# A change to a kernel

A Trainium2 kernel in raw Bass. Each change is traced through the code before it is run; then its result is given, and at the end why.

## The inputs

The reference program's inputs, by name, type and shape:

~~~text
x: float32 [2, 256, 512]
ctx_1024: float32 [2, 512, 128]
mask_SxS2_ff0: float32 [256, 512]
L0_attn_q_weight: float32 [512, 512]
L0_attn_q_scale: float32 [512]
L0_attn_k_weight: float32 [128, 512]
L0_attn_k_scale: float32 [128]
L0_attn_v_weight: float32 [128, 512]
L0_attn_v_scale: float32 [128]
L0_attn_o_weight: float32 [512, 512]
L0_attn_o_scale: float32 [512]
L0_ffn_qweight: int32 [8, 512, 16]
L0_ffn_lut4: float32 [512, 16]
L0_ffn_lut8: float32 [512, 256]
L0_ffn_bias: float32 [512]
~~~

## The kernel

This version passes the check below. Parts that the changes do not touch are left out, as marked.

~~~python
import itertools
import math
from contextlib import ExitStack
import concourse.bass as bass
from concourse import mybir
F32 = mybir.dt.float32
BF16 = mybir.dt.bfloat16
I32 = mybir.dt.int32
U8 = mybir.dt.uint8
ALU = mybir.AluOpType
ACT = mybir.ActivationFunctionType
AX = mybir.AxisListType
P = 128
B, S, D = 2, 256, 512
T2 = 512
H, G, HD = 32, 8, 16
R = H // G
N = B * S
NT = N // P
DT = D // P
QT = S // P
KV = G * HD
VW = 32
Q_PART = (0, 0, 1, 1, 0, 2)
K_PART = (0, 1, 0, 1, 2, 0)
SLOTS = len(Q_PART)
KR = SLOTS * HD
MX_PARTS = 3
KRM = KR + MX_PARTS
MX_ROWS = MX_PARTS * R
HT = P // HD
EPS = 1e-5
LOWEST = -3.4e38
HUGE = 1e6
SAFE = 1e30
LUT = 16
PLANES = 4
EARLY = 2
LEAVES = 6
BITS = 32
WORDS = D // BITS
UNITS = 2 * B * G
SM_RING = 3
MX_RING = 4
L1 = B * G
ROWS_AHEAD = 2
SCORES_AHEAD = 3
SCORES_FIRST = 2
PT_RING = 3
T_RING = 2
A_RING = 3
Q_SENDS = ((0, 0, 1), (0, 1, 2), (0, 2, 4), (1, 0, 2), (1, 2, 4))
Q_FIRST = 3
SPREAD = (((0, 1, 2, 7, 8, 9, 14), (3, 4, 5, 10, 11, 12, 16)),
          ((1, 2, 3, 15, 17, 19, 27), (7, 8, 9, 21, 23, 25, 29)))
STEPS = (4, 3)
MORE_STEPS = ((G + 1, (0, 5, 6, 6, 6, 3, 0, 0, 0, 0)),
              (2 * G + 1, (0, 0, 0, 9, 0, 0, 0, 0)),
              (3 * G + 1, (0, 0, 0, 0, 0, 0, 0, 0)))
LAG = {"norm_x2": 0, "keep_x1": 0, "project_a": 0, "project_o": 0, "ffn": 0, "turn_x1": 0, "second_x1": 0, "third_x1": 0, "turn_o": 0, "turn_x2": 0, "turn_w": 0}
X1_PARTS = ("turn_x1", "second_x1", "third_x1")
Q_STEPS = 11
FIRST_LEAF = 7
POOL_UNITS = range(FIRST_LEAF, L1 - 2)
POOL_LEAVES = 2 * len(POOL_UNITS)
CLAMP = 2.0 ** 125
WARM = (28, 28)
C_COLS = 256
def layer(u):
    return u // (B * G)
def batch(u):
    return u // G % B
def group(u):
    return u % G
def key_tiles(u):
    return (T2 if layer(u) else S) // P
def first_chunk(u):
    return sum(key_tiles(v) for v in range(u))
def fills(u):
    return R * QT if layer(u) else R
def row_block(u, i):
    return i % R * QT + i // R
def first_fill(u):
    return sum(fills(v) for v in range(u))
def head_rows(g):
    return slice(g * R % HT, g * R % HT + R)
def upcoming(u):
    if u == 0:
        return [(v, i) for v in range(SCORES_FIRST, SCORES_AHEAD + 1) for i in range(fills(v))]
    if u + SCORES_AHEAD < L1:
        return [(u + SCORES_AHEAD, i) for i in range(fills(u + SCORES_AHEAD))]
    if L1 <= u + 2 < UNITS:
        return [(u + 2, i) for i in range(fills(u + 2))]
    return []
def root_scales():
    scales_ = [1.0]
    for _ in range(3):
        scales_.append(-math.copysign((abs(scales_[-1]) / 2) ** (1 / 3), scales_[-1]))
    return scales_[:0:-1]
ROOT_SCALES = root_scales()
ROOT_GUESS = 0x5EF9DFC0 - (1 << 31)
def table_plan():
    steps, fills_, free_at, merges = [], [], [(i, 0) for i in range(LEAVES)], 0
# ... lines 104 to 118 left out
def table_pace():
    steps, leaves = table_plan()
# ... lines 121 to 126 left out
        at = (u + 2, R * QT - 1 if k else R * QT - 3)
# ... lines 128 to 143 left out
            done += 1
    assert done == len(merges)
    for (u, k), (_, _, _, freed) in zip(slots, leaves):
        assert not freed or began[freed] < first_chunk(u) + k
    return pace, fill_pace, clamp_pace
def kernel_body(nc, x_tok, x_T, wq_T, wkv_T, wo_T, scales_in, v_scale, o_scale,
                ctx, ctx_T, mask, qweight, lut4, bias, out):
    SIDE = {c: [] for c in range(2 * first_chunk(UNITS) + 2)}
    def side_at(c, what, t, half=1):
        SIDE[2 * c + half].append((what, t))
    for b in range(B):
        for n, t in enumerate(range(b * QT, (b + 1) * QT)):
            at = 2 * first_chunk(G * (b + 1) + 1)
            for slot, what in zip(SPREAD[b][n], ("turn_o", "project_a", "project_o") + X1_PARTS + ("keep_x1",)):
                side_at((at + slot) // 2, what, t, slot % 2)
            at = first_chunk(B * G + G * (b + 1) + 1) if b < B - 1 else first_chunk(UNITS)
            late = b < B - 1
            side_at(at, "norm_x2", t)
            side_at(at + (5 + 2 * n) * late, "turn_x2", t)
            side_at(at + (16 + 2 * n) * late, "ffn", t)
    LAST = 2 * first_chunk(UNITS) + 1
    SIDE[LAST].sort(key=lambda s: ("norm_x2", "turn_x2", "ffn").index(s[0]))
    for o in range(DT):
        side_at(first_chunk(3 * G + 4) + o, "turn_w", o)
    EXTRA = {first_chunk(first) + n: count for first, counts in MORE_STEPS for n, count in enumerate(counts)}
    STEPS_LOW, FILLS_LOW = table_plan()
    PACE, FILL_PACE, CLAMP_PACE = table_pace()
    order = [s for c in sorted(SIDE) for s in SIDE[c] if s[0] not in ("norm_x2", "project_a", "keep_x1")]
    PS_USE = {what: n for n, what in enumerate(order)}
    with ExitStack() as stack:
        def sb(name, shape, dt=F32):
            return stack.enter_context(nc.sbuf_tensor(name, shape, dt))
        def sem(name):
            return stack.enter_context(nc.semaphore(name))
        ident = sb("ident", [P, P])
        ones = sb("ones", [P, P])
        xT = sb("xT", [P, DT, N])
        wqT = sb("wqT", [P, DT, D])
        wkvT = sb("wkvT", [P, DT, 2 * KV])
        woT = sb("woT", [P, DT, D])
        x = sb("x", [P, NT, D])
        O = sb("O", [P, NT, D])
        QA = sb("QA", [P, B, HT, DT, S], BF16)
# ... lines 187 to 190 left out
        SM = sb("SM", [P, SM_RING, R * QT, T2])
# ... lines 192 to 200 left out
        clamp_high = sb("clamp_high", [P, DT, LUT // 2])
        clamp_low = sb("clamp_low", [P, DT, LUT // 2])
        clamp_scale = sb("clamp_scale", [P, DT, LUT // 2])
        clamp_bias = sb("clamp_bias", [P, DT, LUT // 2])
        planes = sb("planes", [P, DT, PLANES, WORDS], I32)
        scl = sb("scl", [P, DT + 1])
        wsum = sb("wsum", [P, DT + 1])
        biasb = sb("biasb", [P, D])
        oT = sb("oT", [P, DT, P])
        tmp2 = sb("tmp2", [P, D])
        parts = sb("parts", [P, 3, DT, S], BF16)
        minus = sb("minus", [P, P], BF16)
        tmp = sb("tmp", [P, D])
        bound = sb("bound", [P, 4])
        fits = sb("fits", [P, 2], I32)
        limit = sb("limit", [P, 4])
        guard_tmp = sb("guard_tmp", [P, 2, P])
        stats = sb("stats", [P, QT, 6])
        mv = sb("mv", [P, QT, 2])
        var = sb("var", [P, QT])
        root = sb("root", [P, 3, QT])
        def free(slot, start, size):
            return SM[:, slot].rearrange("p a t -> p (a t)")[:, start:start + size]
        wq_raw = free(0, 0, DT * D).rearrange("p (i o) -> p i o", i=DT)
        wkv_raw = free(0, DT * D, DT * 2 * KV).rearrange("p (i o) -> p i o", i=DT)
        abs_q = free(0, DT * (D + 2 * KV), D)
        abs_kv = free(0, DT * (D + 2 * KV) + D, 2 * KV)
        wo_raw = free(1, 0, DT * D).rearrange("p (i o) -> p i o", i=DT)
        cT = free(1, DT * D, B * T2)
        cN = free(1, DT * D + B * T2, B * T2)
        qf = (free(2, 0, DT * S).rearrange("p (o n) -> p o n", o=DT), SM[:, 2, DT:2 * DT, S:T2])
        kf = free(2, 2 * T2, N)
        abs_o = SM[:, 2, DT + 1:DT + 1 + D // S, 0:S]
        sv = free(2, 3 * T2, KV)
        identb = free(2, 3 * T2 + KV, P // 2).bitcast(BF16)
        mxb = free(2, 3 * T2 + KV + P // 2, QT * P).bitcast(BF16).rearrange("p (a q n) -> p a q n", a=2, q=QT)
        so = tmp[:]
        B_COL = 8
        q_parts = [flat[:, 0:3 * DT * S].rearrange("p (s o n) -> p s o n", s=3, o=DT)
# ... lines 240 to 243 left out
        OT = wkvT[:, 0, :]
        x2T = wkvT[:, 1:3, :].rearrange("p a (b n) -> p (a b) n", n=P)
        w_low = xT
        def place(n, o):
            return w_low[:, o] if n < 0 else wqT[:, n] if n < DT else leaf[:, n - DT]
        def x1_part(what, t):
            return parts[:, X1_PARTS.index(what), :, t % QT * P:(t % QT + 1) * P]
        def by_dim(row):
            return row.rearrange("p (o d h) -> p o h d", o=DT, d=HD)
        def inputs(row):
            return row.rearrange("p (w k b) -> p w k b", w=WORDS, k=4)
        w_lowT = wqT
        PT = stack.enter_context(nc.psum_tensor("PT", [P, T_RING, 512], F32))
        PA = stack.enter_context(nc.psum_tensor("PA", [P, A_RING, 512], F32))
        PO = stack.enter_context(nc.psum_tensor("PO", [P, 512], F32))
        maxima_rows = [PO[VW * j:VW * j + MX_PARTS, S:2 * S].bitcast(BF16).rearrange("p (r n) -> p r n", r=2) for j in range(2)]
        PM = stack.enter_context(nc.psum_tensor("PM", [P, 512], F32))
        PS = stack.enter_context(nc.psum_tensor("PS", [P, 512], F32))
        def q_psum(b, o):
            bank = PS[:] if (b, o // 2) == (1, 0) else PT[:, 0 if b else o // 2, :]
            return bank[:, (o % 2) * S:(o % 2 + 1) * S]
        LAST_BANKS = {("turn_x2", NT - 1): PA[:, 0], ("ffn", NT - 2): PA[:, 1], ("ffn", NT - 1): PT[:, 0]}
        def ps_bank(what, t):
            return LAST_BANKS.get((what, t), PS[:])
        ld_planes = sem("ld_planes")
        ld_x = sem("ld_x")
        ld_wq = sem("ld_wq")
        ld_wkv = sem("ld_wkv")
        ld_scales = sem("ld_scales")
        ld_wo = sem("ld_wo")
        ld_xn = sem("ld_xn")
        ld_ctx = sem("ld_ctx")
        ld_mask = sem("ld_mask")
        ld_lut = sem("ld_lut")
        const_ready = sem("const_ready")
        pool_own = sem("pool_own")
        dve_own = sem("dve_own")
        guarded = sem("guarded")
        act_own = sem("act_own")
        masks_ready = sem("masks_ready")
        clamps = sem("clamps")
# ... lines 285 to 305 left out
        a_full = sem("a_full")
        sm_ready = sem("sm_ready")
        sub_done = sem("sub_done")
        t_full = sem("t_full")
        exp_done = sem("exp_done")
        pv_done = sem("pv_done")
        po_free = sem("po_free")
        pm_full = sem("pm_full")
        pm_free = sem("pm_free")
        ps_full = sem("ps_full")
        ps_free = sem("ps_free")
        x1_ready = sem("x1_ready")
        x1_kept = sem("x1_kept")
        x2_ready = sem("x2_ready")
        qa2_first = [sem(f"qa2_first{b}") for b in range(B)]
        qa2_rest = [sem(f"qa2_rest{b}") for b in range(B)]
        y_ready = sem("y_ready")
        y_sent = sem("y_sent")
        block = stack.enter_context(nc.Block())
        def dma_tile(eng, dst, src, s):
            eng.dma_start(dst, src).then_inc(s, 16)
        @block.sync
        def _(sp):
            dma_tile(sp, wkv_raw, wkv_T.rearrange("(t p) n -> p t n", p=P), ld_wkv)
            dma_tile(sp, xT[:], x_T.rearrange("(t p) n -> p t n", p=P), ld_x)
            dma_tile(sp, wq_raw, wq_T.rearrange("(t p) n -> p t n", p=P), ld_wq)
            dma_tile(sp, cT, ctx_T, ld_ctx)
            dma_tile(sp, cN.rearrange("p (t d) -> p t d", d=KV), ctx.rearrange("(t p) d -> p t d", p=P), ld_ctx)
            dma_tile(sp, wo_raw, wo_T.rearrange("(t p) n -> p t n", p=P), ld_wo)
            dma_tile(sp, lut[:], lut4, ld_lut)
            dma_tile(sp, biasb[:], bias.rearrange("(a o) -> a o", a=1).broadcast_to([P, D]), ld_lut)
            def send_k(ka, source, ready):
                for s in range(SLOTS):
                    dma_tile(sp, ka[s * HD:(s + 1) * HD, :, :], source[:, K_PART[s]], ready)
            def send_q(n):
                b, o0, o1 = Q_SENDS[n]
                sp.wait_ge(q_split, 2 + n)
                for s in range(SLOTS):
                    dma_tile(sp, QA[s * HD:(s + 1) * HD, b, :, o0:o1, :], q_parts[b][:, Q_PART[s], o0:o1, :], qa_ready[n])
            sp.wait_ge(q_split, 1)
            send_k(KA1, k_parts, ka1_ready)
# ... lines 347 to 353 left out
            dma_tile(sp, maskq[:], mask.rearrange("(t p) k -> p t k", p=P), ld_mask)
            def rows_of_x1(b, o0, o1, ready):
                for s in range(SLOTS):
                    dma_tile(sp, QA[s * HD:(s + 1) * HD, b, :, o0:o1, :], parts[:, Q_PART[s], o0:o1, :], ready)
            for b in range(B):
                sp.wait_ge(ps_free, PS_USE[(X1_PARTS[-1], QT * (b + 1) - 1)] + 1)
                sp.wait_ge(a_full, first_fill(G * (b + 1)))
                sp.wait_ge(t_full, 2 * first_chunk(G * (b + 1)))
                rows_of_x1(b, 0, EARLY * R * HD // P, qa2_first[b])
                rows_of_x1(b, EARLY * R * HD // P, DT, qa2_rest[b])
            for t in range(NT):
                sp.wait_ge(y_ready, t + 1)
                dma_tile(sp, out[t * P:(t + 1) * P, :], O[:, t, :], y_sent)
            sp.wait_ge(y_sent, 16 * NT)
        @block.gpsimd
        def _(pool):
            own = [0]
            def link(ins):
                own[0] += 1
                ins.then_inc(pool_own, 1)
                pool.wait_ge(pool_own, own[0])
            nc.gpsimd.memset(ones[:], 1.0)
# ... lines 376 to 378 left out
            link(nc.gpsimd.memset(V1[:], 0.0))
            nc.gpsimd.memset(V1[:, :, :, HD:HD + 1], 1.0).then_inc(const_ready, 1)
            pool.wait_ge(const_ready, 2)
            nc.gpsimd.memset(KA1[KR:KRM], -1.0).then_inc(const_ready, 1)
            pool.wait_ge(const_ready, 3)
            link(nc.gpsimd.memset(mxb, 0.0))
            nc.gpsimd.tensor_copy(identb, ident[:]).then_inc(const_ready, 1)
            nc.gpsimd.tensor_scalar(minus[:], ident[:], -(HD ** 0.5), None, ALU.mult).then_inc(const_ready, 1)
            def split_maxima(u):
                pool.wait_ge(sm_ready, first_fill(u + 1))
                if u >= 2:
                    pool.wait_ge(rows_full, u - 1)
                split_ = [mxb[:, u % 2, :, s * R:(s + 1) * R].rearrange("p q r -> p r q") for s in range(MX_PARTS)]
                whole = mx[:, u % MX_RING, :].rearrange("p (r q) -> p r q", q=QT)
                left = mx_left[:].rearrange("p (r q) -> p r q", q=QT)
                link(nc.gpsimd.tensor_copy(split_[0], whole))
                link(nc.gpsimd.tensor_tensor(left, whole, split_[0], ALU.subtract))
                link(nc.gpsimd.tensor_copy(split_[1], left))
                nc.gpsimd.tensor_tensor(split_[2], left, split_[1], ALU.subtract).then_inc(mx_split, 1)
            def split_context():
# ... lines 399 to 401 left out
                nc.gpsimd.tensor_tensor(abs_o, wo_raw[:, 0].rearrange("p (a o) -> p a o", o=S),
                                        wo_raw[:, 1].rearrange("p (a o) -> p a o", o=S), ALU.add).then_inc(wo_sums, 1)
                yield
                pool.wait_ge(ld_ctx, 32)
                pool.wait_ge(abs_ready, 2)
                pool.wait_ge(signs, 2)
                for n in range(0, B * T2, C_COLS):
# ... lines 409 to 412 left out
                    link(nc.gpsimd.tensor_copy(c_parts[:, 1, cols], cT[:, cols]))
                    nc.gpsimd.tensor_tensor(c_parts[:, 2, cols], cT[:, cols], c_parts[:, 1, cols], ALU.subtract).then_inc(c_split, 1)
                    yield
                pool.wait_ge(ka1_ready, 16 * SLOTS)
                link(nc.gpsimd.memset(V2[:], 0.0))
                yield
                link(nc.gpsimd.memset(V2[:, :, :, HD:HD + 1], 1.0))
                nc.gpsimd.tensor_copy(V2[:, :, :, 0:HD], cN.rearrange("p (t g d) -> p t g d", g=G, d=HD)).then_inc(v2_ready, 1)
                yield
                pool.wait_ge(signs, 3)
                pool.wait_ge(scales, 4)
                for i in range(DT):
                    nc.gpsimd.tensor_tensor(woT[:, i, :], woT[:, i, :], so, ALU.mult).then_inc(wo_scaled, 1)
                    yield
            def clamp(o, n, where, merges_before):
# ... lines 428 to 440 left out
                nc.gpsimd.tensor_scalar(row, row, clamp_high[:, o, n:n + 1], clamp_low[:, o, n:n + 1],
                                        ALU.min, ALU.max).then_inc(leaf_ready, 1)
            clamped = [0]
            leaves_left = iter(FILLS_LOW)
            def shift(u):
                for i in range(R * QT):
                    pool.wait_ge(sm_ready, first_fill(u) + i + 1)
                    n = row_block(u, i)
                    row = SM[:, u % SM_RING, n, :]
                    nc.gpsimd.tensor_scalar(row, row, -1.0, mx[:, u % MX_RING, n:n + 1], ALU.mult, ALU.add).then_inc(sub_done, 1)
                    for _ in range(CLAMP_PACE.get((u, i), 0)):
                        clamp(*next(leaves_left))
# ... lines 453 to 465 left out
        def _(act):
            own = [0]
            def link(ins):
                own[0] += 1
                ins.then_inc(act_own, 1)
                act.wait_ge(act_own, own[0])
            dma_tile(act, planes[:], qweight[:, :, 0:PLANES, :], ld_planes)
# ... lines 473 to 481 left out
            nc.scalar.activation(k_parts[:, 0], PA[:, 0, :], ACT.Copy, scale=wsum[:, 4:5])
            nc.scalar.activation(kf, PA[:, 0, :], ACT.Copy, scale=wsum[:, 4:5]).then_inc(q_out, 1)
            act.wait_ge(scales, 2)
            for b in range(B):
# ... lines 486 to 494 left out
            def exps(u, k):
                c = first_chunk(u) + k
                if c >= PT_RING:
                    act.wait_ge(pv_done, c - PT_RING + 1)
                for j in range(2):
                    act.wait_ge(t_full, 2 * c + j + 1)
                    nc.scalar.activation(PTs[:, c % PT_RING, j * 512:(j + 1) * 512], PT[:, (2 * c + j) % T_RING, :],
                                         ACT.Exp, scale=-1.0 if layer(u) else 1.0).then_inc(exp_done, 1)
                    if j == 0:
                        for what, t in SIDE[2 * c]:
                            side(what, t)
            def rows(u):
                act.wait_ge(rows_full, u + 1)
                b, g = batch(u), group(u)
                heads = head_rows(g)
                for j in range(2):
                    nc.scalar.activation(QA[KR:KRM, b, heads.start + 2 * j:heads.start + 2 * j + 2, g * R // HT, :], maxima_rows[j],
                                         ACT.Copy).then_inc(rows_out, 1)
            def unload(u):
                act.wait_ge(pv_done, first_chunk(u + 1))
                if u >= 1:
                    act.wait_ge(pm_full, u)
                nc.scalar.activation(OT, PO[:, 0:S], ACT.Copy).then_inc(po_free, 1)
            def side(what, t):
                if what == "keep_x1":
                    act.wait_ge(x1_ready, t + 1)
                    nc.scalar.activation(x[:, t].rearrange("p (o h d) -> p o h d", o=DT, d=HD), by_dim(O[:, t]), ACT.Copy).then_inc(x1_kept, 1)
                if what not in ("turn_o", "turn_x2", "turn_w") + X1_PARTS:
                    return
                act.wait_ge(ps_full, PS_USE[(what, t)] + 1)
                turned = ps_bank(what, t).rearrange("p (o n) -> p o n", o=DT)
                if what in ("turn_o", "turn_x2"):
                    nc.scalar.activation(oT2[t % 2], turned, ACT.Copy).then_inc(ps_free, 1)
                if what in X1_PARTS:
                    if what == "turn_x1" and t >= QT:
                        act.wait_ge(qa2_first[t // QT - 1], 16 * SLOTS)
                        act.wait_ge(qa2_rest[t // QT - 1], 16 * SLOTS)
                    nc.scalar.activation(x1_part(what, t), turned, ACT.Copy, scale=HD ** -0.5).then_inc(ps_free, 1)
                if what == "turn_w":
                    nc.scalar.activation(w_lowT[:, :, t * P:(t + 1) * P], turned, ACT.Copy).then_inc(ps_free, 1)
            def fill(o, n, where, merges_before):
                if merges_before:
                    act.wait_ge(merged, merges_before)
                nc.scalar.activation(inputs(place(where, o)), bit[:, o, 0], ACT.Identity, scale=clamp_scale[:, o, n:n + 1],
                                     bias=clamp_bias[:, o, n:n + 1]).then_inc(leaf_signed, 1)
# ... lines 540 to 559 left out
        def _(dve):
            own = [0]
            def link(ins):
                own[0] += 1
                ins.then_inc(dve_own, 1)
                dve.wait_ge(dve_own, own[0])
            def step(ins):
                own[0] += 1
                ins.then_inc(dve_own, 1)
                value = own[0]
                yield
                dve.wait_ge(dve_own, value)
# ... lines 572 to 582 left out
            vec.tensor_reduce(bound[:, 3:4], scl[:], AX.X, ALU.add, apply_absolute_value=True)
            vec.tensor_reduce(bound[:, 1:2], abs_q, AX.X, ALU.add).then_inc(abs_ready, 1)
            def scale(total, given, extra, out_):
                link(vec.tensor_scalar(out_, total, 1.0 / D, 1e-8, ALU.mult, ALU.max))
                return vec.scalar_tensor_tensor(out=out_, in0=out_, scalar=extra, in1=given, op0=ALU.mult, op1=ALU.mult)
            dve.wait_ge(sums_ready, 1)
            scale(PM[:, DT:DT + 1], scl[:, 4:5], 1.0, wsum[:, 4:5]).then_inc(scales, 1)
            dve.wait_ge(sums_ready, 2)
            scale(PM[:, 0:DT], scl[:, 0:4], HD ** -0.5, wsum[:, 0:4]).then_inc(scales, 1)
            def split(src, dst, done):
                yield from step(vec.tensor_tensor(src, src, dst[0], ALU.subtract))
                yield from step(vec.tensor_copy(dst[1], src))
                yield vec.tensor_tensor(dst[2], src, dst[1], ALU.subtract).then_inc(done, 1)
            guards = [0]
            def guard(flag, infinity, *rows, firsts=()):
                def step(ins):
                    guards[0] += 1
                    ins.then_inc(guarded, 1)
                    dve.wait_ge(guarded, guards[0])
                before = guards[0]
# ... lines 603 to 619 left out
            def columns(rows):
                return [rows[:, o, n:n + P] for o in range(rows.shape[1]) for n in range(0, rows.shape[2], P)]
            def finish(steps):
                for _ in steps:
                    pass
            def split_q(n):
                b, o0, o1 = Q_SENDS[n]
                dve.wait_ge(q_out, 1 + b * DT + o1)
                guard(qkv_fits, HUGE * HD ** -0.5, *columns(qf[b][:, o0:o1]), firsts=columns(q_parts[b][:, 0, o0:o1]))
                return split(qf[b][:, o0:o1], [q_parts[b][:, s, o0:o1] for s in range(3)], q_split)
# ... lines 630 to 649 left out
            for t in range(NT):
                vec.tensor_tensor(V1[:, t, :, 0:HD], PO[:, t * KV:(t + 1) * KV].rearrange("p (g d) -> p g d", g=G),
                                  sv.rearrange("p (g d) -> p g d", g=G), ALU.mult).then_inc(v_out, 1)
            dve.wait_ge(v_out, NT)
            guard(qkv_fits, HUGE, *[V1[:, t, :, 0:HD] for t in range(NT)])
            def output_scales():
                dve.wait_ge(sums_ready, 3)
                link(scale(PS[:], vo_scales[:, KV:KV + D], 1.0, so))
                link(vec.tensor_reduce(all_s, so, AX.X, ALU.add, apply_absolute_value=True))
                link(vec.tensor_scalar(all_s, all_s, 1.0, float(D), ALU.add, ALU.mult))
                link(vec.tensor_tensor(most, most, all_s, ALU.mult))
                vec.tensor_scalar(fits[:, 1:2], most, SAFE, None, ALU.is_lt).then_inc(scales, 2)
                dve.wait_ge(scales, 4)
                dve.reg_load(o_fits, fits[0:1, 1:2])
            def weights():
# ... lines 665 to 667 left out
                for b in range(8):
                    ins = vec.tensor_scalar(masks[:, :, :, :, b], planes[:], b, 0x01010101,
                                            ALU.logical_shift_right, ALU.bitwise_and)
                    if b == 7:
                        ins.then_inc(masks_ready, 1)
                    if b % 2:
                        yield
# ... lines 675 to 681 left out
                link(vec.tensor_scalar(clamp_bias[:], clamp_bias[:], -2.0 * CLAMP, CLAMP, ALU.mult, ALU.add))
                vec.tensor_scalar(clamp_scale[:], clamp_bias[:], -2.0, None, ALU.mult).then_inc(clamps, 1)
                yield
                dve.wait_ge(clamps, 1)
# ... lines 686 to 696 left out
            def maxima(u, i):
# ... lines 698 to 701 left out
                if layer(u):
                    if u >= L1 + SM_RING:
                        dve.wait_ge(t_full, 2 * first_chunk(u - SM_RING + 1))
                    if u == L1 and i == 0:
                        dve.wait_ge(ld_mask, 16)
# ... lines 707 to 712 left out
                    vec.tensor_tensor_reduce(SM[:, u % SM_RING, n, :], PA[:, f % A_RING, :], maskq[:, n % QT, :], 1.0, LOWEST,
                                             ALU.add, ALU.max, mx[:, u % MX_RING, n:n + 1]).then_inc(sm_ready, 1)
                    tick()
                else:
                    vec.tensor_reduce(mx[:, u % MX_RING, QT * i:QT * (i + 1)], PA[:, f % A_RING, :].rearrange("p (q k) -> p q k", q=QT),
                                      AX.X, ALU.max).then_inc(sm_ready, 1)
                    tick()
                    tick()
            def normalise(u):
                if u == 0:
                    for n in range(Q_FIRST):
                        dve.wait_ge(qa_ready[n], 16 * SLOTS)
                if u >= L1 and group(u) == 0:
                    dve.wait_ge(x1_kept, QT * (batch(u) + 1))
                dve.wait_ge(pm_full, u + 1)
                pm = PM[:, 0:QT * P].rearrange("p (q r v) -> p q r v", q=QT, r=R)
                ready = step(vec.reciprocal(rsum[:], pm[:, :, :, HD:HD + 1]))
                next(ready)
                tick()
                next(ready, None)
                t = batch(u) * QT
                vec.tensor_tensor(
                    O[:, t:t + QT, group(u) * R * HD:(group(u) + 1) * R * HD].rearrange("p q (r d) -> p q r d", r=R),
                    pm[:, :, :, 0:HD], rsum[:].broadcast_to([P, QT, R, HD]), ALU.mult).then_inc(pm_free, 1)
            def layernorm(src, dst, ready, t):
                n = len(src)
                for i in range(n):
                    ins = vec.bn_stats(stats[:, i], src[i])
                    if i == n - 1:
                        yield from step(ins)
                for i in range(n):
                    ins = vec.bn_aggr(mv[:, i], stats[:, i])
                yield from step(ins)
                v, y, guess, t1 = var[:, 0:n], root[:, 0, 0:n], root[:, 1, 0:n], root[:, 2, 0:n]
                yield from step(vec.tensor_scalar(v, mv[:, 0:n, 1], EPS, None, ALU.add))
                yield from step(vec.tensor_scalar(guess.bitcast(I32), v.bitcast(I32), 1, None, ALU.logical_shift_right))
                yield from step(vec.tensor_scalar(y.bitcast(I32), guess.bitcast(I32), -1.0, float(ROOT_GUESS), ALU.mult, ALU.add))
                for scaled in ROOT_SCALES:
                    if n == 1:
                        yield from step(vec.scalar_tensor_tensor(out=t1, in0=y, scalar=v, in1=y, op0=ALU.mult, op1=ALU.mult))
                    else:
                        yield from step(vec.tensor_tensor(t1, y, v, ALU.mult))
                        yield from step(vec.tensor_tensor(t1, t1, y, ALU.mult))
                    yield from step(vec.scalar_tensor_tensor(out=y, in0=t1, scalar=-3.0 * scaled ** 2, in1=y, op0=ALU.add, op1=ALU.mult))
                for i in range(n):
                    given = src[i] if len(dst[i].shape) == 2 else src[i].rearrange("p (o h d) -> p o h d", o=DT, d=HD)
                    vec.tensor_scalar(dst[i], given, mv[:, i, 0:1], y[:, i:i + 1], ALU.subtract, ALU.mult).then_inc(ready, 1)
                yield
                dve.wait_ge(ready, t + n)
            def side(what, t):
                if what == "project_o":
                    if t == 0:
                        dve.wait_ge(ld_xn, 16)
                    dve.wait_ge(ps_full, PS_USE[(what, t)] + 1)
                    guard(o_fits, HUGE, *columns(PS[:].rearrange("p (a n) -> p a n", a=1)))
                    vec.tensor_tensor(tmp[:], PS[:], x[:, t], ALU.add).then_inc(ps_free, 1)
                    yield
                    dve.wait_ge(ps_free, PS_USE[(what, t)] + 1)
                    yield from layernorm([tmp[:]], [by_dim(O[:, t])], x1_ready, t)
                if what == "norm_x2":
                    dve.wait_ge(pm_free, B * G + (t // QT + 1) * G)
                    if t < NT - QT:
                        yield from step(vec.tensor_tensor(tmp[:], O[:, t], x[:, t], ALU.add))
                        yield from layernorm([tmp[:]], [x[:, t]], x2_ready, t)
                    elif t == NT - QT:
                        sums_ = [tmp[:], tmp2[:]]
                        for i in range(QT):
                            ins = vec.tensor_tensor(sums_[i], O[:, t + i], x[:, t + i], ALU.add)
                        yield from step(ins)
                        yield from layernorm(sums_, [x[:, t + i] for i in range(QT)], x2_ready, t)
                if what == "ffn":
                    dve.wait_ge(x2_ready, t + 1)
                    yield from step(vec.tensor_tensor(tmp[:], x[:, t], biasb[:], ALU.add))
                    dve.wait_ge(ps_full, PS_USE[(what, t)] + 1)
                    vec.tensor_tensor(tmp[:], tmp[:], ps_bank(what, t), ALU.add).then_inc(ps_free, 1)
                    yield
                    dve.wait_ge(ps_free, PS_USE[(what, t)] + 1)
                    yield from layernorm([tmp[:]], [O[:, t]], y_ready, t)
            def between():
                for c in sorted(SIDE):
                    for what, t in SIDE[c]:
                        while now[0] < c // 2 + LAG[what]:
                            yield "early"
                        yield from side(what, t)
            def tick():
                next(rest, None)
            work = weights()
            now = [-1]
            rest = between()
            for u in range(SCORES_FIRST):
                for i in range(fills(u)):
                    maxima(u, i)
            for u in range(UNITS):
                ahead = upcoming(u)
                if u == 4:
                    output_scales()
                for k in range(key_tiles(u)):
                    for v, i in ahead[k * len(ahead) // key_tiles(u):(k + 1) * len(ahead) // key_tiles(u)]:
                        maxima(v, i)
                    now[0] = first_chunk(u) + k
                    if k == key_tiles(u) - 1 - layer(u) and u >= 1:
                        normalise(u - 1)
                    for n in range(max(STEPS[layer(u)], PACE[first_chunk(u) + k])):
                        if n < PACE[first_chunk(u) + k]:
                            next(work, None)
                        if n < STEPS[layer(u)]:
                            tick()
                    for _ in range(EXTRA.get(first_chunk(u) + k, 0)):
                        tick()
            normalise(UNITS - 1)
            now[0] = first_chunk(UNITS)
            for _ in rest:
                pass
        @block.tensor
        def _(pe):
            mm = nc.tensor.matmul
            def sums(cols, total, n, ready):
                pe.wait_ge(abs_ready, ready)
                if n == 1:
                    last = mm(cols, total, ones[:, 0:1], start=True, stop=True)
                else:
                    last = mm(cols, ones[:], total, start=True, stop=True)
                return last
            pe.wait_ge(const_ready, 1)
            for _ in range(WARM[0]):
                mm(PT[:, 0, 0:P], ones[:], ident[:], start=True, stop=True)
            pe.wait_ge(ld_x, 16)
            pe.wait_ge(signs, 1)
            for i in range(DT):
                last = mm(PA[:, 0, :], wkvT[:, i, 0:KV], xT[:, i, :], start=(i == 0), stop=(i == DT - 1))
            last.then_inc(q_ready, 1)
            sums(PM[:, DT:DT + 1], abs_kv[:, 0:KV], 1, 1)
            sums(PM[:, P:P + KV], abs_kv[:, KV:2 * KV], KV, 1).then_inc(sums_ready, 1)
            def project_q(b, tiles):
                for o in tiles:
                    if (b, o) == (1, 2):
                        pe.wait_ge(q_out, 1 + 2)
                    for i in range(DT):
                        last = mm(q_psum(b, o), wqT[:, i, o * P:(o + 1) * P], xT[:, i, b * S:(b + 1) * S],
                                  start=(i == 0), stop=(i == DT - 1))
                    last.then_inc(q_ready, 1)
            pe.wait_ge(signs, 2)
            project_q(0, range(1))
            pe.wait_ge(scales, 1)
            for o in range(DT):
                last = sums(PM[:, o:o + 1], abs_q[:, o * P:(o + 1) * P], 1, 2)
            mm(PM[:, B_COL:B_COL + 4], ones[:], bound[:, 0:4], start=True, stop=True).then_inc(sums_ready, 1)
            project_q(0, range(1, DT))
            for t in range(NT):
                for i in range(DT):
                    last = mm(PO[:, t * KV:(t + 1) * KV], xT[:, i, t * P:(t + 1) * P], wkvT[:, i, KV:2 * KV],
                              start=(i == 0), stop=(i == DT - 1))
            last.then_inc(q_ready, 1)
            project_q(1, range(DT))
            def scores(u, i):
# ... lines 868 to 887 left out
                else:
                    for q in range(QT):
                        last = mm(PA[:, f % A_RING, q * S:(q + 1) * S], QA[0:KR, b, (g * R + i) % HT, g * R // HT, q * P:(q + 1) * P],
                                  KA1[0:KR, g, b * S:(b + 1) * S], start=True, stop=True)
                last.then_inc(a_full, 1)
            def turn_maxima(u):
                pe.wait_ge(mx_split, u + 1)
                if u == 0:
                    pe.wait_ge(v_out, NT)
                    pe.wait_ge(const_ready, 4)
                else:
                    pe.wait_ge(rows_out, 2 * u)
                for r in range(R):
                    for q in range(QT):
                        last = nc.tensor.transpose(maxima_rows[r // 2][:, r % 2, q * P:(q + 1) * P],
                                                   mxb[:, u % 2, q, r:r + (MX_PARTS - 1) * R + 1:R], identb,
                                                   tile_position=(0, VW * (r // 2)))
                last.then_inc(rows_full, 1)
            def direct(u, k, j):
                c = first_chunk(u) + k
                n = 2 * c + j
                if n < T_RING:
                    pe.wait_ge(q_out, 1 + B * DT)
                else:
                    pe.wait_ge(exp_done, n - T_RING + 1)
                b, g = batch(u), group(u)
                if k == 0 and j == 0:
                    pe.wait_ge(rows_out, 2 * (u + 1))
                mm(PT[:, n % T_RING, :], KA1[0:KRM, g, b * S + k * P:b * S + (k + 1) * P],
                   QA[0:KRM, b, g * R % HT + 2 * j:g * R % HT + 2 * j + 2, g * R // HT, :], start=True, stop=True).then_inc(t_full, 1)
            def turn(u, k, j):
                c = first_chunk(u) + k
                n = 2 * c + j
                pe.wait_ge(exp_done, n - T_RING + 1)
                for i in range(4 * j, 4 * j + 4):
                    if k == 0:
                        pe.wait_ge(sub_done, R * QT * (u - L1) + i // QT + (i % QT) * R + 1)
                    last = nc.tensor.transpose(PT[:, n % T_RING, (i % 4) * P:(i % 4 + 1) * P],
                                               SM[:, u % SM_RING, i, k * P:(k + 1) * P], ident[:])
                last.then_inc(t_full, 1)
            def product(u, k):
                c = first_chunk(u) + k
# ... lines 930 to 934 left out
                V = V2 if layer(u) else V1
                if u == B * G and k == 0:
                    pe.wait_ge(v2_ready, 1)
                for r in range(R):
                    last = mm(PO[VW * r:VW * (r + 1), 0:S], V[:, batch(u) * key_tiles(u) + k, group(u), :],
                              PTs[:, c % PT_RING, r * S:(r + 1) * S], start=(k == 0), stop=(k == key_tiles(u) - 1),
                              tile_position=(0, VW * r))
                last.then_inc(pv_done, 1)
            def warm(bank, times):
                for _ in range(times):
                    mm(bank[:, 0:P], ones[:], ident[:], start=True, stop=True)
            def ps_claim(what, t, n):
                if (what, t) in LAST_BANKS:
                    return
                if n == 0:
                    pe.wait_ge(scales, 4)
                else:
                    pe.wait_ge(ps_free, n)
            def turn_unit(u):
                pe.wait_ge(po_free, u + 1)
                if u == 0:
                    pe.wait_ge(v_out, NT)
                else:
                    pe.wait_ge(pm_free, u)
                for q in range(QT):
                    last = nc.tensor.transpose(PM[:, q * P:(q + 1) * P], OT[:, q * P:(q + 1) * P], ident[:])
                last.then_inc(pm_full, 1)
            def side(what, t):
                if what in ("norm_x2", "keep_x1"):
# ... lines 964 to 972 left out
                if what == "project_o":
                    for i in range(DT // 2, DT):
                        last = mm(PS[:], tile[:, i, :], woT[:, i, :], start=False, stop=(i == DT - 1))
                    last.then_inc(ps_full, 1)
                    return
                n = PS_USE[(what, t)]
                if what == "turn_o":
                    pe.wait_ge(pm_free, (t // QT + 1) * G)
                if what == "turn_x1":
                    pe.wait_ge(x1_ready, t + 1)
                if what == "turn_x2":
                    pe.wait_ge(x2_ready, t + 1)
                if what == "turn_w":
                    pe.wait_ge(merged, (LUT // 2 - 1) * DT)
                if what in X1_PARTS[1:]:
                    pe.wait_ge(const_ready, 5)
                ps_claim(what, t, n)
                bank = ps_bank(what, t)
                if what == "ffn":
                    turned = ("turn_x2", t if t < NT - QT else NT - 1)
                    pe.wait_ge(ps_free, max(PS_USE[turned], PS_USE[("turn_w", DT - 1)]) + 1)
                    for i in range(DT):
                        last = mm(bank, tile[:, i, :], w_lowT[:, i, :], start=(i == 0), stop=(i == DT - 1))
                elif what in X1_PARTS[1:]:
                    last = mm(bank.rearrange("p (o n) -> p o n", o=DT), minus[:], x1_part(X1_PARTS[X1_PARTS.index(what) - 1], t),
                              start=False, stop=True, skip_group_check=True)
                elif what == "turn_x1":
                    for i in range(DT):
                        last = mm(bank[:, i * P:(i + 1) * P], O[:, t, i * P:(i + 1) * P], ident[:],
                                  start=(i == 0), stop=(i == DT - 1), is_transpose=True)
                else:
                    src = {"turn_o": O, "turn_x2": x, "turn_w": w_low}[what]
                    for i in range(DT):
                        last = nc.tensor.transpose(bank[:, i * P:(i + 1) * P], src[:, t, i * P:(i + 1) * P], ident[:])
                last.then_inc(ps_full, 1)
            for i in range(fills(0)):
                scores(0, i)
            for i in range(fills(1)):
                scores(1, i)
            turn_maxima(0)
            for u in range(UNITS):
                ahead = upcoming(u)
                for k in range(key_tiles(u)):
# ... lines 1016 to 1034 left out
                    if u == 3 and k == 0:
                        pe.wait_ge(q_out, 1 + B * DT)
                        pe.wait_ge(wo_sums, 1)
                        mm(PS[:], ones[:], abs_o, start=True, stop=True).then_inc(sums_ready, 1)
                    if k == 1 and u >= 1:
                        turn_unit(u - 1)
# ... lines 1041 to 1046 left out
            turn_unit(UNITS - 1)
            pe.wait_ge(exp_done, 2 * first_chunk(UNITS))
            warm(PT[:, 0], WARM[1])
            for what, t in SIDE[LAST]:
                side(what, t)
_OUT = ((B, S, D), "float32")
def kernel(**inputs):
# ... lines 1054 to 1059 left out
    def by_dim(rows):
        return rows.reshape(-1, KV // HD, HD, *rows.shape[1:]).swapaxes(1, 2).reshape(rows.shape)
# ... lines 1062 to 1073 left out
    for name, v in lay.items():
        v = np.ascontiguousarray(v)
        arrays[f"in_{name}"] = v
        args.append(nc.dram_tensor(f"in_{name}", v.shape, mybir.dt.from_np(v.dtype), kind="ExternalInput").ap())
    out = nc.dram_tensor("out_0", (N, D), F32, kind="ExternalOutput").ap()
# ... lines 1079 to 1082 left out
~~~

## The check

Each version is built for the chip and then run in the instruction-level simulator with its race detector on. The run must end, and the outputs must be finite and agree with the reference within bounds. A version can fail by a data race, a semaphore race, a deadlock, NaN or inf, wrong values, a read of memory that it has not written, or a refusal by the build. The simulator fills memory that was never written with NaN and refuses most reads of bytes that still belong to an earlier tile.

## Change 1, to the kernel above

~~~diff
--- before.py
+++ after.py
@@ -54,6 +54,8 @@
 SPREAD = (((0, 1, 2, 7, 8, 9, 14), (3, 4, 5, 10, 11, 12, 16)),
           ((1, 2, 3, 15, 17, 19, 27), (7, 8, 9, 21, 23, 25, 29)))
 STEPS = (4, 3)
+FEWER_STEPS = {3 * G + 1: 1, 3 * G + 2: 0, 3 * G + 3: 1, 3 * G + 4: 1}
+X2_TURNS = (9, 13)
 MORE_STEPS = ((G + 1, (0, 5, 6, 6, 6, 3, 0, 0, 0, 0)),
               (2 * G + 1, (0, 0, 0, 9, 0, 0, 0, 0)),
               (3 * G + 1, (0, 0, 0, 0, 0, 0, 0, 0)))
@@ -159,7 +161,7 @@
             at = first_chunk(B * G + G * (b + 1) + 1) if b < B - 1 else first_chunk(UNITS)
             late = b < B - 1
             side_at(at, "norm_x2", t)
-            side_at(at + (5 + 2 * n) * late, "turn_x2", t)
+            side_at(at + X2_TURNS[n] * late, "turn_x2", t)
             side_at(at + (16 + 2 * n) * late, "ffn", t)
     LAST = 2 * first_chunk(UNITS) + 1
     SIDE[LAST].sort(key=lambda s: ("norm_x2", "turn_x2", "ffn").index(s[0]))
@@ -216,6 +218,7 @@
         limit = sb("limit", [P, 4])
         guard_tmp = sb("guard_tmp", [P, 2, P])
         stats = sb("stats", [P, QT, 6])
+        late_stats = sb("late_stats", [P, QT, 2, 6])
         mv = sb("mv", [P, QT, 2])
         var = sb("var", [P, QT])
         root = sb("root", [P, 3, QT])
@@ -321,6 +324,7 @@
         qa2_rest = [sem(f"qa2_rest{b}") for b in range(B)]
         y_ready = sem("y_ready")
         y_sent = sem("y_sent")
+        ffn_half = sem("ffn_half")
         block = stack.enter_context(nc.Block())
         def dma_tile(eng, dst, src, s):
             eng.dma_start(dst, src).then_inc(s, 16)
@@ -734,14 +738,24 @@
                 vec.tensor_tensor(
                     O[:, t:t + QT, group(u) * R * HD:(group(u) + 1) * R * HD].rearrange("p q (r d) -> p q r d", r=R),
                     pm[:, :, :, 0:HD], rsum[:].broadcast_to([P, QT, R, HD]), ALU.mult).then_inc(pm_free, 1)
-            def layernorm(src, dst, ready, t):
+            late = [woT[:, i, :] for i in range(2 * QT)]
+            def late_sums(first, end):
+                t = NT - QT
+                for i in range(QT):
+                    ins = vec.tensor_tensor(late[i][:, first:end], O[:, t + i, first:end], x[:, t + i, first:end], ALU.add)
+                yield from step(ins)
+                for i in range(QT):
+                    ins = vec.bn_stats(late_stats[:, i, int(first > 0)], late[i][:, first:end])
+                yield from step(ins)
+            def layernorm(src, dst, ready, t, partial=None):
                 n = len(src)
+                if partial is None:
+                    for i in range(n):
+                        ins = vec.bn_stats(stats[:, i], src[i])
+                        if i == n - 1:
+                            yield from step(ins)
                 for i in range(n):
-                    ins = vec.bn_stats(stats[:, i], src[i])
-                    if i == n - 1:
-                        yield from step(ins)
-                for i in range(n):
-                    ins = vec.bn_aggr(mv[:, i], stats[:, i])
+                    ins = vec.bn_aggr(mv[:, i], stats[:, i] if partial is None else partial[:, i].rearrange("p a b -> p (a b)"))
                 yield from step(ins)
                 v, y, guess, t1 = var[:, 0:n], root[:, 0, 0:n], root[:, 1, 0:n], root[:, 2, 0:n]
                 yield from step(vec.tensor_scalar(v, mv[:, 0:n, 1], EPS, None, ALU.add))
@@ -775,12 +789,22 @@
                         yield from step(vec.tensor_tensor(tmp[:], O[:, t], x[:, t], ALU.add))
                         yield from layernorm([tmp[:]], [x[:, t]], x2_ready, t)
                     elif t == NT - QT:
-                        sums_ = [tmp[:], tmp2[:]]
+                        yield from late_sums(D - R * HD, D)
+                        yield from layernorm([late[i] for i in range(QT)], [x[:, t + i] for i in range(QT)], x2_ready, t, late_stats)
                         for i in range(QT):
-                            ins = vec.tensor_tensor(sums_[i], O[:, t + i], x[:, t + i], ALU.add)
+                            ins = vec.tensor_tensor(late[QT + i], x[:, t + i], biasb[:], ALU.add)
                         yield from step(ins)
-                        yield from layernorm(sums_, [x[:, t + i] for i in range(QT)], x2_ready, t)
-                if what == "ffn":
+                if what == "ffn" and t >= NT - QT:
+                    n = t - (NT - QT)
+                    row = late[QT + n]
+                    for half in range(2):
+                        cols = slice(half * S, (half + 1) * S)
+                        dve.wait_ge(ffn_half, 2 * n + half + 1)
+                        yield from step(vec.tensor_tensor(row[:, cols], row[:, cols], ps_bank(what, t)[:, cols], ALU.add))
+                        ins = vec.bn_stats(late_stats[:, 0, half], row[:, cols])
+                    yield from step(ins)
+                    yield from layernorm([row], [O[:, t]], y_ready, t, late_stats)
+                elif what == "ffn":
                     dve.wait_ge(x2_ready, t + 1)
                     yield from step(vec.tensor_tensor(tmp[:], x[:, t], biasb[:], ALU.add))
                     dve.wait_ge(ps_full, PS_USE[(what, t)] + 1)
@@ -812,13 +836,18 @@
                     now[0] = first_chunk(u) + k
                     if k == key_tiles(u) - 1 - layer(u) and u >= 1:
                         normalise(u - 1)
-                    for n in range(max(STEPS[layer(u)], PACE[first_chunk(u) + k])):
+                    steps = FEWER_STEPS.get(u, STEPS[layer(u)])
+                    for n in range(max(steps, PACE[first_chunk(u) + k])):
                         if n < PACE[first_chunk(u) + k]:
                             next(work, None)
-                        if n < STEPS[layer(u)]:
+                        if n < steps:
                             tick()
                     for _ in range(EXTRA.get(first_chunk(u) + k, 0)):
                         tick()
+            for what, t in SIDE[LAST]:
+                if what == "norm_x2" and t == NT - QT:
+                    dve.wait_ge(pm_free, UNITS - 1)
+                    finish(late_sums(0, D - R * HD))
             normalise(UNITS - 1)
             now[0] = first_chunk(UNITS)
             for _ in rest:
@@ -989,10 +1018,16 @@
                 ps_claim(what, t, n)
                 bank = ps_bank(what, t)
                 if what == "ffn":
-                    turned = ("turn_x2", t if t < NT - QT else NT - 1)
+                    turned = ("turn_x2", t)
                     pe.wait_ge(ps_free, max(PS_USE[turned], PS_USE[("turn_w", DT - 1)]) + 1)
-                    for i in range(DT):
-                        last = mm(bank, tile[:, i, :], w_lowT[:, i, :], start=(i == 0), stop=(i == DT - 1))
+                    for n in range(2 if t >= NT - QT else 1):
+                        cols = slice(n * S, (n + 1) * S) if t >= NT - QT else slice(0, D)
+                        for i in range(DT):
+                            last = mm(bank[:, cols], tile[:, i, :], w_lowT[:, i, cols], start=(i == 0), stop=(i == DT - 1))
+                        if t >= NT - QT:
+                            last.then_inc(ffn_half, 1)
+                    if t >= NT - QT:
+                        return
                 elif what in X1_PARTS[1:]:
                     last = mm(bank.rearrange("p (o n) -> p o n", o=DT), minus[:], x1_part(X1_PARTS[X1_PARTS.index(what) - 1], t),
                               start=False, stop=True, skip_group_check=True)
~~~

### Trace

1. The diff, in order.
 - FEWER_STEPS lowers the `tick()` count for units 25 to 28. X2_TURNS moves the early `turn_x2` slots from +5, +7 to +9, +13.
 - New SBUF `late_stats` [P,2,2,6]; new semaphore `ffn_half`.
 - `late` names the four rows of `woT`. `late_sums` adds O and x over a column range and takes its statistics. `layernorm` gains `partial`.
 - `norm_x2` at t=2 uses `late` and also adds x and `biasb` into `late[2]`, `late[3]`.
 - `ffn` at t=2,3 runs on Vector in two halves, gated by `ffn_half`.
 - The main Vector loop uses `steps`, and runs `late_sums(0, 448)` before `normalise(31)`.
 - Tensor `ffn` waits for its own `turn_x2`; for t=2,3 it writes two column halves of `PA[:, 1]` and `PT[:, 0]`, increments `ffn_half` and returns before `ps_full`.

2. Slots. Layer 0 has 16 units of 2 chunks and layer 1 has 16 of 4, so `first_chunk(25)` = 32+36 = 68 and `first_chunk(28)` = 80. `norm_x2` 0 and 1 sit at 68, `turn_x2` 0 at 77, `turn_x2` 1 at 81, `turn_w` at 80 to 83, `ffn` at 84 and 86. `PS_USE` is recomputed from the sorted order, so the numbers follow. `ffn` 0 and 1 wait for the larger of `turn_x2` and `turn_w` 3, which is `turn_w` 3.

3. Could fewer ticks leave Tensor blocked on `x2_ready`? One early `norm_x2` takes 13 ticks: the sum, statistics, aggregate, three for the variance and guess, six for the root, one for the output. From chunk 68, with 2 ticks from `maxima` per chunk, 1 per `normalise` and the new step counts, the running totals are 1, 4, 8, 11 in unit 25, then 13, 15, 18, 20 in unit 26, then 23, 26 at chunks 76 and 77. `x2_ready` 1 is issued at chunk 72 and is needed at 77; 2 is issued at 77 and is needed at 81. Vector does not need Tensor's later chunks to get there. `next(work)` still runs PACE times, because the range is the maximum of the two counts.

4. Chunk 81 now has two PS uses in one half slot: `turn_x2` 1, then `turn_w` 1. `ps_claim` for the second waits for Scalar's `ps_free` of the first. Both engines take `SIDE[163]` in the same order. Scalar reaches it once that chunk's exponentials have their `t_full`; Tensor's placement of `side` beside `turn` is in left-out lines 1016-1034. No cycle appears in the printed lines.

5. Is `oT2` overwritten early? `turn_x2` 2 reuses slot 0 after `ffn` 0 at chunk 84. Scalar waits for the `ps_full` of `turn_x2` 2, which Tensor issues after that `ffn`; matmuls complete in program order by the Trainium skill's "TensorE: Matmul & The Clock Gate". At the end `ffn` 2 waits for `ps_free` of `turn_x2` 2 and reads slot 0 while Scalar fills slot 1. `ffn` 3 waits for `turn_x2` 3. Both increments come from Scalar in order.

6. Is `woT` dead when `late` writes it? Its last reader is `project_o` of t=3. Vector itself waited for that `ps_full`, and `normalise(24)` waits for `x1_kept` 4, which depends on `x1_ready` 4. Gpsimd's scaling of `woT` precedes that projection. So Vector's writes come after every reader.

7. `late_sums(0, 448)`: `dve.wait_ge(pm_free, UNITS - 1)` is 31, so units 0 to 30 are normalised. Columns 0:448 of batch 1 are groups 0 to 6, units 24 to 30. Unit 31 supplies 448:512, and `norm_x2` waits for `pm_free` 32 before adding those. The rows x[:, 2:4] are complete through `x1_kept` 4. Any unfinished early `ffn` uses `tmp` and `stats`, not these buffers.

8. Statistics: `bn_stats` of 448 and of 64 columns go to halves 0 and 1; `partial[:, i]` becomes [P, 12] for `bn_aggr`. Unequal sizes give a right answer if the aggregate weighs by count. The Trainium skill does not say; the six-value records being concatenated are of the kind the one-record call already uses. All four halves are written before `bn_aggr`, with `step` waits between. In `ffn` both halves of `late_stats[:, 0]` are rewritten after the previous aggregate was waited for.

9. `late[2]` and `late[3]` are written after `dve.wait_ge(ready, t + n)`, which is `x2_ready` 4, and `step` waits for the last. They are read only in `ffn`. `biasb` was already used by `ffn` 0. The name `late` is local to the Vector function, so the boolean of the same name does not reach it.

10. `ffn_half` rises to 1, 2 for t=2 and 3, 4 for t=3; Vector waits for `2 * n + half + 1`, the same values. No later item needs the `ps_full` or `ps_free` that these two no longer increment: they are last in `order`. `y_ready` still reaches 3 and 4.

11. Does the split collide in a PSUM bank? After `ffn_half` 1, Tensor writes columns 256:512 of `PA[:, 1]` while Vector may read 0:256 of that bank in all quadrants. By the Trainium skill's "PSUM — Partial Sum Buffer", a Tensor write beside a Vector read in one bank and quadrant collides even at disjoint columns. Nothing printed orders them, so this is a real hazard on silicon.

12. Does the check see step 11? Similar overlap appears in the starting code. `project_q(0, range(1))` fills columns 0:256 of `PT[:, 0]`, and o=1 then writes 256:512 with no wait for `q_out`. Send 0 covers o=0 alone, which points to Scalar reading that half meanwhile, although Scalar's wait is left out. Likewise `turn_maxima`, after its first call, writes `PO` columns 256:512 waiting only for `rows_out` and `mx_split`, while `unload` may read 0:256. Since that version passes, the detector appears to judge by bytes; this remains the main doubt.

13. Does `start=True` of the second half harm the first? It clears bits over the bank, not data. The first half's group has already ended, and nothing accumulates there again. The layer-0 score tiles start twice in one bank in the same way.

14. Space: `late_stats` adds 96 bytes per partition, and one semaphore is added; both are small.

15. Weighing: no certain deadlock, stale read or wrong index was found. The riskiest new access is Vector reading half 0 of `PA[:, 1]` while Tensor writes half 1. For the bytes, `dve.wait_ge(ffn_half, 2 * n + half + 1)` closes it; for the bank, only the precedent in step 12 speaks. The forecast is a pass, with a bank conflict as the leading alternative.

Verdict before the run: it passes the check (chance of passing: 73 in 100).

### Result

The version failed with a data race.

~~~text
PsumBankConflict: PSUM bank conflict (core 0): DVE READ(PA) and the earlier PE WRITE(PA) both use PSUM bank 3, partitions 0-31, and nothing orders them: the earlier instruction is PE instruction #1628 and engine DVE is only synchronized with PE instructions through #1624.
Prior Instruction I-5803 :  PE Matmult out=[dt.float32@PA_set+768:[[1536, 128], [1, 256]]] in=[dt.float32@wqT_set+1792:[[2048, 128], [1, 256]], dt.float32@oT_set+384:[[512, 128], [1, 128]]] start_tensor_calc=False stop_tensor_calc=True tile_size=(128, 128) tile_position=(0, 0)  update:S[ffn_half]++1
Current Instruction I-3215 : DVE TensorTensor wait:S[ffn_half]>=1 out=[dt.float32@woT_set+1024:[[2048, 128], [1, 256]]] in=[dt.float32@woT_set+1024:[[2048, 128], [1, 256]], dt.float32@PA_set+512:[[1536, 128], [1, 256]]] op=AluOpType.add  update:S[dve_own]++1
~~~

## Trying a fix

Step 11 found this: the DVE add of `PA[:, 1]`, released by `ffn_half` 1, meets PE instruction #1628 of the second half in bank 3; DVE knows PE only through #1624. Each half needs its own bank, for t=2 and t=3, keeping the overlap.

~~~diff
--- before.py
+++ after.py
@@ -266,7 +266,8 @@
             bank = PS[:] if (b, o // 2) == (1, 0) else PT[:, 0 if b else o // 2, :]
             return bank[:, (o % 2) * S:(o % 2 + 1) * S]
-        LAST_BANKS = {("turn_x2", NT - 1): PA[:, 0], ("ffn", NT - 2): PA[:, 1], ("ffn", NT - 1): PT[:, 0]}
-        def ps_bank(what, t):
-            return LAST_BANKS.get((what, t), PS[:])
+        LAST_BANKS = {("turn_x2", NT - 1): (PA[:, 0],), ("ffn", NT - 2): (PA[:, 1], PA[:, 2]),
+                      ("ffn", NT - 1): (PT[:, 0], PT[:, 1])}
+        def ps_bank(what, t, half=0):
+            return LAST_BANKS.get((what, t), (PS[:],))[half]
         ld_planes = sem("ld_planes")
         ld_x = sem("ld_x")
@@ -801,5 +802,5 @@
                         cols = slice(half * S, (half + 1) * S)
                         dve.wait_ge(ffn_half, 2 * n + half + 1)
-                        yield from step(vec.tensor_tensor(row[:, cols], row[:, cols], ps_bank(what, t)[:, cols], ALU.add))
+                        yield from step(vec.tensor_tensor(row[:, cols], row[:, cols], ps_bank(what, t, half)[:, cols], ALU.add))
                         ins = vec.bn_stats(late_stats[:, 0, half], row[:, cols])
                     yield from step(ins)
@@ -1024,5 +1025,5 @@
                         cols = slice(n * S, (n + 1) * S) if t >= NT - QT else slice(0, D)
                         for i in range(DT):
-                            last = mm(bank[:, cols], tile[:, i, :], w_lowT[:, i, cols], start=(i == 0), stop=(i == DT - 1))
+                            last = mm(ps_bank(what, t, n)[:, cols], tile[:, i, :], w_lowT[:, i, cols], start=(i == 0), stop=(i == DT - 1))
                         if t >= NT - QT:
                             last.then_inc(ffn_half, 1)
~~~

The four late halves now use `PA[:, 1]`, `PA[:, 2]`, `PT[:, 0]` and `PT[:, 1]`, so no Tensor write follows into a bank being read. `x2_ready` puts every `maxima` read of `PA` before these writes, and the final `exp_done` wait covers `PT`. No PSUM is added. The remaining risk is a hidden fault in the later statistics, chiefly the aggregate of 448 and 64 columns; that seems small. Chance of passing: 88 in 100.

The patched version passed the check.

The pass confirms that the bank conflict is gone and that no second fault appears in the check; the patched version was not run on a chip. The patch cures the fault and adds no order: the half-by-half overlap stays, and the whole change is kept. It gives up only two more PSUM banks at the end, `PA[:, 2]` and `PT[:, 1]`, which are idle then. The pair for t=3 was never run apart from the pair for t=2.

## Why change 1 failed

The deciding rule is bank by 32-partition quadrant, disjoint columns included; it comes from the Trainium skill's "PSUM — Partial Sum Buffer" and the check applies it. Before the change, one `ps_full` increment followed all four full-width matmuls, so Vector read a bank that Tensor had left. A chip would be harmed when the accesses overlap: that page measured `PSUM_COLLISION` and wrong read data.

The trace in hindsight. Step 11 found the exact pair and the rule. Step 12 went wrong: "the detector appears to judge by bytes". It assumed two overlaps in the passing kernel that the print does not establish. For `q_psum(0, 0)`, Scalar's wait is left out and may cover both tiles of the bank. For `PO`, the places of the later `turn_maxima` calls and of `unload`, and the opening lines of `product`, are left out too. Neither case could outweigh a rule already cited.

The printed code pointed the other way. Layer-0 `scores` writes both halves of a bank and only then does `last.then_inc(a_full, 1)`. Step 13 cites those score tiles for `start=True` and passes over that single increment.

Step 15 therefore ranked an unordered same-bank access below an inferred precedent. The slot and tick counts in steps 2 and 3 recount correctly. The uneven record sizes that step 8 weighed did not stop the patched version from passing.

To carry over. When a change lets one engine use part of a PSUM bank while another engine may still be in the rest, compare banks and quadrants, not columns. An apparent precedent whose ordering waits are unseen does not show that the checker judges by bytes.
